# A change to a kernel

A Trainium2 kernel in raw Bass. Each change is traced through the code before it is run; then its result is given, and at the end why.

## The kernel

This version passes the check below. Parts that the changes do not touch are left out, as marked.

~~~python
import numpy as np
import concourse.bass as bass
from concourse import mybir
from contextlib import ExitStack
F32 = mybir.dt.float32
F32R = mybir.dt.float32r
I32 = mybir.dt.int32
U32 = mybir.dt.uint32
ALU = mybir.AluOpType
ACT = mybir.ActivationFunctionType
AX = mybir.AxisListType
P = 128
B, S, D = 8, 100, 512
SK = 722
H, DH = 16, 32
DC = D // P
HPC = P // DH
# ... lines 18 to 41 left out
PARTS = ((0, 0), (0, 1), (1, 0))
MASKED = -1.0e30
SPLIT = ((0, 256), (256, 512), (512, SK))
# ... lines 45 to 47 left out
def piece_ahead(pe, env, what, bank):
    wk, wv, ctx = env.wide_first[0:2], env.wide_first[2:4], env.mid_first
    for c in range(DC):
        for n, m in PARTS:
            first, last_one = c == 0 and (n, m) == PARTS[0], c == DC - 1 and (n, m) == PARTS[-1]
            if what[0] == "k":
                g, (k0, k1) = what[1], SEG[what[2]]
                last = pe.matmul(bank[:, 0:k1 - k0], wk[n][:, c, g * P:(g + 1) * P], ctx[m][:, c, k0:k1],
                                 start=first, stop=last_one)
            else:
                kc = what[1]
                last = pe.matmul(bank[:, :], ctx[n][:, c, kc * P:(kc + 1) * P], wv[m][:, c, :],
                                 start=first, stop=last_one)
# ... lines 61 to 63 left out
def layer_norm(nc, env, loads, inputs=None):
    with ExitStack() as cx:
        def sb(n, s):
            return cx.enter_context(nc.sbuf_tensor(env.name(n), s, F32))
        def sem(n):
            return env.semaphore(n)
        x, xnT, ident = env.x, env.xnT, env.ident
        stats = sb("ln_stats", [S, B, 6])
        mv = sb("ln_mean_var", [S, B, 2])
        std = sb("ln_std", [S, B])
        rstd = sb("ln_rstd", [S, B])
        xn = sb("ln_xn", [S, B, D])
# ... lines 76 to 81 left out
        with nc.Block() as block:
            @block.vector
            def _(dve):
                for t in range(B):
                    if inputs:
                        dve.wait_ge(x_in[t], 16)
                    dve.bn_stats(stats[:, t, :], x[:, t, :]).then_inc(stats_done, 1)
                for t in range(B):
                    dve.wait_ge(stats_done, t + 1)
                    dve.bn_aggr(mv[:, t, :], stats[:, t, :]).then_inc(var_done, 1)
                dve.wait_ge(var_done, B)
                dve.tensor_scalar(stats[:, :, 0], mv[:, :, 1], EPS, None, ALU.add).then_inc(var_done, 1)
                dve.wait_ge(std_done, 1)
                dve.reciprocal(rstd[:, :], std[:, :]).then_inc(rstd_done, 1)
                dve.wait_ge(rstd_done, 1)
                for t in range(B):
                    dve.tensor_scalar(xn[:, t, :], x[:, t, :], mv[:, t, 0:1], rstd[:, t:t + 1],
# ... lines 99 to 107 left out
            def _(act):
# ... lines 109 to 112 left out
                act.activation(std[:, :], stats[:, :, 0], ACT.Sqrt).then_inc(std_done, 1)
# ... lines 114 to 137 left out
def attention(nc, env, layer, masked, w_q, b_q, w_k, b_k, w_v, b_v, w_o, b_o):
    with ExitStack() as cx:
        def sb(n, s, dt=F32):
            return cx.enter_context(nc.sbuf_tensor(env.name(n), s, dt))
        def sem(n):
            return env.semaphore(n)
# ... lines 144 to 149 left out
        ahead = layer == 1
        NS = len(SPLIT)
        high_ready, low_ready = sem("high_ready"), sem("low_ready")
        with ExitStack() as cq:
# ... lines 154 to 157 left out
            else:
                wq, wk_raw, wv_raw = (cq.enter_context(nc.sbuf_tensor(env.name(n), [P, DC, D], F32))
# ... lines 160 to 168 left out
            bo = cq.enter_context(nc.sbuf_tensor(env.name("bo"), [S, D], F32))
            if masked:
                zrow = cq.enter_context(nc.sbuf_tensor(env.name("zrow"), [P, D], F32))
                zrow_done, rows_zeroed = sem("zrow_done"), sem("rows_zeroed")
            with nc.Block() as block:
                @block.sync
                def _(sp):
                    if ahead:
                        sp.dma_start(bq[:, :], b_q).then_inc(wq_in, 16)
                    sp.dma_start(bo[:, :], b_o.broadcast_to([S, D])).then_inc(bo_in, 16)
# ... lines 179 to 188 left out
                def _(pool):
# ... lines 190 to 192 left out
                    pool.tensor_scalar(bo[:, :], bo[:, :], env.gate[0:S, layer:layer + 1], None, ALU.mult)\
                        .then_inc(bo_scaled, 1)
                    pool.wait_ge(bo_scaled, 1)
                    for t in range(B):
                        pool.tensor_tensor(x[:, t, :], x[:, t, :], bo[:, :], ALU.add).then_inc(x_biased, 1)
# ... lines 198 to 210 left out
                def _(dve):
                    dve.wait_ge(wq_in, 16 if ahead else 32)
                    for n in range(2 * DC):
                        m, half = n // 2, n % 2
                        dve.wait_ge(q_mm, n + 1)
                        dve.tensor_scalar(qT[:, m, half * TH:(half + 1) * TH], pq[n % 2][:, :], bq[:, m:m + 1],
                                          float(DH) ** -0.5, ALU.add, ALU.mult).then_inc(q_done, 1)
# ... lines 218 to 221 left out
                        if not ahead and 4 <= n < 4 + NS:
                            k0, k1 = SPLIT[n - 4]
# ... lines 224 to 226 left out
                if not ahead:
                    @block.scalar
                    def _(act):
# ... lines 230 to 233 left out
                        for k0, k1 in SPLIT:
# ... lines 235 to 237 left out
        v = [first_values, sb("v1", [P, KC, D])]
        pTs = sb("pTs", [P, 2, HPC, KC, S])
        kT, kT_place = env.kT, [sb(f"kT_place{n}", [P, DC, SK]) for n in range(2)]
        qb = [[sb(f"qb{p}{part}", [P, DC, S], F32R) for part in ("_high", "_low")] for p in range(2)]
        probs = [sb(f"probs{n}", [S, SK]) for n in range(2 * HPC - 2)] + last_probs
        NG = H // HPC
        less_max, sums = sb("less_max", [S, NG, 2, HPC]), sb("sums", [S, NG, 2, HPC])
# ... lines 245 to 264 left out
        xn, stats, mv, std, rstd = env.xn, env.ln_stats, env.ln_mean_var, env.ln_std, env.ln_rstd
# ... lines 266 to 321 left out
        def make_piece(pe, what, b, first_batch=False):
# ... lines 323 to 326 left out
            pe.wait_ge(low_ready, b * NS + 1 + sum(k1 < end for _, k1 in SPLIT))
            for c in range(DC):
                for x, y in PARTS:
                    first, last_one = c == 0 and (x, y) == PARTS[0], c == DC - 1 and (x, y) == PARTS[-1]
                    if what[0] == "k":
                        m, (k0, k1) = what[1], SEG[what[2]]
                        last = pe.matmul(pk[:, 0:k1 - k0], wk[x][:, c, m * P:(m + 1) * P], ctx[y][:, c, k0:k1],
                                         start=first, stop=last_one)
                    else:
                        kc = what[1]
                        last = pe.matmul(pk[0:keys_of(kc), :], ctx[x][:, c, kc * P:kc * P + keys_of(kc)],
                                         wv[y][:, c, :], start=first, stop=last_one)
# ... lines 339 to 345 left out
        def piece_rest(dve, what, b, p):
            pk = bank_of(what)
            if what[0] == "k":
                m, (k0, k1) = what[1], SEG[what[2]]
                dve.wait_ge(k_high, b * (2 * DC) + K_ORDER.index(what) + 1)
                dve.scalar_tensor_tensor(out=kT[1][:, m, k0:k1], in0=pk[:, 0:k1 - k0], scalar=bk[:, m:m + 1],
                                         in1=kT[0][:, m, k0:k1].bitcast(F32), op0=ALU.add, op1=ALU.subtract)\
# ... lines 353 to 357 left out
        def split_high(act, part):
            k0, k1 = SPLIT[part]
            act.activation(ctx[0][:, :, k0:k1], raw[:, :, k0:k1], ACT.Copy).then_inc(high_ready, 1)
        def split_low(dve, b, part):
            k0, k1 = SPLIT[part]
            dve.wait_ge(high_ready, b * NS + part + 1)
# ... lines 364 to 368 left out
        with nc.Block() as block:
# ... lines 370 to 393 left out
            def _(pool):
# ... lines 395 to 397 left out
                def prepare(b, p, turn):
# ... lines 399 to 408 left out
                    high, low = (qb[p][part][:, :, :] for part in range(2))
# ... lines 410 to 419 left out
            def _(pe):
                def scores(b, p, g, seg, first=False):
# ... lines 422 to 424 left out
                    if not first:
# ... lines 426 to 511 left out
                def body(b, p, left):
# ... lines 513 to 515 left out
                    for h in HALVES:
                        if h < NHALF or left:
                            scores(*at_half(b, p, h))
                        tb, _, tg, late = at_half(b, p, h - 2)
                        turn = h < NHALF + 2 or left
                        _, pieces = beside(b, h)
                        if h % 2 == 0:
                            weighted_values(b, p, h // 2 - 2, left)
# ... lines 524 to 529 left out
                        if h == HALVES[-1]:
                            outputs(b, left)
# ... lines 532 to 543 left out
            def _(dve):
                dve.memset(pt[:, :, :], 0.0).then_inc(pt_clear, 1)
                dve.sem_inc(res_done, 1)
                def maxima(b, p, g, seg):
# ... lines 548 to 554 left out
                    for j in range(HPC):
                        scores, least_of = ps[j][0:S, 0:k1 - k0], less_max[:, g, seg, j:j + 1]
                        if masked:
                            dve.tensor_tensor_reduce(out=scores, in0=scores, in1=madd[p][:, k0:k1], scale=-1.0,
                                                     scalar=3.0e38, op0=ALU.add, op1=ALU.min,
# ... lines 560 to 569 left out
                def factors(b, g):
# ... lines 571 to 573 left out
                    dve.tensor_tensor(factor[:, g, :, :], share[:, g, :, :], sums[:, g, :, :], ALU.mult)\
                        .then_inc(weighed, 1)
                    dve.wait_ge(weighed, n)
                    dve.tensor_tensor(total[:, g, :], factor[:, g, 0, :], factor[:, g, 1, :], ALU.add)\
# ... lines 578 to 589 left out
                def layer_norm_of(t0, t1):
                    part = 1 if t0 else 0
                    dve.wait_ge(res_done, t1 + 1)
                    for t in range(t0, t1):
                        dve.bn_stats(stats[:, t, :], x[:, t, :]).then_inc(stats_done, 1)
                    for t in range(t0, t1):
                        dve.wait_ge(stats_done, t + 1)
                        dve.bn_aggr(mv[:, t, :], stats[:, t, :]).then_inc(var_done, 1)
                    dve.wait_ge(var_done, t1 + part)
                    dve.tensor_scalar(stats[:, t0:t1, 0], mv[:, t0:t1, 1], EPS, None, ALU.add).then_inc(var_done, 1)
                    dve.wait_ge(std_done, part + 1)
                    dve.reciprocal(rstd[:, t0:t1], std[:, t0:t1]).then_inc(rstd_done, 1)
                    dve.wait_ge(rstd_done, part + 1)
                    for t in range(t0, t1):
                        dve.tensor_scalar(xn[:, t, :], x[:, t, :], mv[:, t, 0:1], rstd[:, t:t + 1],
# ... lines 605 to 607 left out
                if ahead:
# ... lines 609 to 628 left out
                    for part in range(NS):
                        split_low(dve, 1, part)
# ... lines 631 to 662 left out
                def body(b, p, left):
                    def residual():
# ... lines 665 to 667 left out
                        dve.scalar_tensor_tensor(out=xb, in0=pp[0:S, :], scalar=env.gate[0:S, layer:layer + 1], in1=xb,
                                                 op0=ALU.mult, op1=ALU.add).then_inc(res_done, 1)
                    for h in HALVES:
# ... lines 671 to 673 left out
                        if h < NHALF or left:
# ... lines 675 to 677 left out
                        if seg == 0 and (h < NHALF + 2 or left):
                            normalised(tg, 2)
                            normalised(tg, 3)
                        if h == NHALF and not left:
# ... lines 682 to 684 left out
                        if seg == 1 and (h < NHALF or left):
# ... lines 686 to 688 left out
                        if seg == 1 and (h < NHALF or left):
# ... lines 690 to 693 left out
                        if left == 2:
                            for part in {10: (0, 1), 11: (2,)}.get(h, ()):
                                split_low(dve, b + 2, part)
# ... lines 697 to 699 left out
            def _(act):
# ... lines 701 to 710 left out
                def exponents(b, g, seg, heads, first=False):
                    k0, k1 = SEG[seg]
                    for j in heads:
                        if not first:
                            act.wait_ge(t_mm, 2 * (b * H + (g * HPC + j - 7)))
                        act.wait_ge(max_ready, b * (2 * H) + ((g * 2 + seg) * HPC + j + 1))
                        act.activation(probs[g % 2 * HPC + j][:, k0:k1], ps[j][0:S, 0:k1 - k0], ACT.Exp,
                                       bias=less_max[:, g, seg, j:j + 1], scale=-1.0 if masked else 1.0,
                                       accum_out=sums[:, g, seg, j:j + 1]).then_inc(exp_done, 1)
# ... lines 720 to 722 left out
                def next_high(b, part):
                    act.wait_ge(ctx_in, b * 16)
                    act.wait_ge(piece_mm, b * NPIECE + (PIECES.index(LAST_READER[part]) + 1 - NPIECE))
                    split_high(act, part)
# ... lines 727 to 764 left out
                def body(b, p, left):
                    for h in HALVES:
# ... lines 767 to 770 left out
                        if h < NHALF + 3 or left:
                            turned(lb, lg, 2 * l_late + 1)
                        active = h < NHALF or left
# ... lines 774 to 785 left out
                        if h < NHALF + 2 or left:
# ... lines 787 to 789 left out
                        if left == 2:
                            for part in {10: (0, 1), 11: (2,)}.get(h, ()):
                                next_high(b + 2, part)
                over_batches(body)
                def roots(t0, t1, part):
                    act.wait_ge(var_done, t1 + part + 1)
                    act.activation(std[:, t0:t1], stats[:, t0:t1, 0], ACT.Sqrt).then_inc(std_done, 1)
# ... lines 797 to 803 left out
def dense_and_route(nc, env, layer, E, K, gate_b, b_up, w_down, b_down):
    swiglu = layer == 0
# ... lines 806 to 808 left out
    with ExitStack() as cx:
        def sb(n, s, dt=F32):
            return cx.enter_context(nc.sbuf_tensor(env.name(n), s, dt))
        def sem(n):
            return env.semaphore(n)
# ... lines 814 to 819 left out
                return [later.enter_context(nc.sbuf_tensor(env.name("after"), s, dt)) for s in shapes]
        if not swiglu:
            env.w_first = before_it(*[[P, 4, 512]] * AHEAD_W, dt=F32)
            hidden_low, wd_low = before_it([P, FC, T], [P, 8, D])
        hT = sb("hT", [P, FC, T])
        wd = [sb("wd", [P, 8, D]), env.wu[:, 2:4, :].rearrange("p c (m n) -> p (c m) n", n=D)]
# ... lines 826 to 837 left out
        if not swiglu:
            rowb, gb = sb("rowb", [P, D]), sb("gb", [P, E])
        ones, before = sb("ones", [P, P]), sb("before", [P, P])
# ... lines 841 to 860 left out
        if swiglu:
            with ExitStack() as later:
                second, *env.xg_first = [later.enter_context(nc.sbuf_tensor(env.name("after"), s, dt)) for s, dt in (
                    ([P, K, 3, NS], F32R), ([P, D], F32), ([P, D], F32))]
# ... lines 865 to 908 left out
        gate = env.gate[:, 2 + layer:3 + layer]
# ... lines 910 to 918 left out
        env.x_in = [sem(f"x_in{p}") for p in range(2 if swiglu else 1)]
        shapes_ready, rows_back, env.sum_begun = sem("shapes_ready"), sem("rows_back"), sem("sum_begun")
# ... lines 921 to 930 left out
        with nc.Block() as block:
            @block.sync
            def _(sp):
                if not swiglu:
                    sp.dma_start(b1[:, :], b_up).then_inc(small_in, 16)
                    sp.dma_start(gb[:, :], gate_b.broadcast_to([P, E])).then_inc(small_in, 16)
                    sp.dma_start(rowb[:, :], b_down.broadcast_to([P, D])).then_inc(small_in, 16)
# ... lines 938 to 941 left out
                x_rows = env.moe_sum[1] if swiglu else env.x_rows
# ... lines 943 to 953 left out
                def begin_sum(t):
# ... lines 955 to 959 left out
                    sp.dma_start(env.moe_sum[0][t * P:t * P + P - new, :], acc[new:P, t, :]).then_inc(env.sum_begun, 16)
# ... lines 961 to 1245 left out
            def _(dve):
# ... lines 1247 to 1265 left out
                else:
                    dve.wait_ge(small_in, 48)
                    link(dve.tensor_tensor(logit[:, :, :], by_tiles, gb[:, :].unsqueeze(1).broadcast_to([P, G, E]),
                                           ALU.add))
# ... lines 1270 to 1273 left out
                if swiglu:
                    link(dve.tensor_scalar(z[:, :], z[:, :], 1.0, None, ALU.add))
# ... lines 1276 to 1278 left out
                link(dve.tensor_reduce(red[:, :], logit[:, :, :], AX.X, ALU.add))
# ... lines 1280 to 1289 left out
                part, n, at = eq[:, :, :, :].rearrange("s t k e -> s t (k e)"), K, 0
                while n > 1:
# ... lines 1292 to 1294 left out
                    link(dve.tensor_tensor(half_sum, part[:, :, 0:n * E], part[:, :, n * E:2 * n * E], ALU.add))
                    part, at = half_sum, at + G * n * E
# ... lines 1297 to 1308 left out
                link(dve.tensor_reduce(red[:, :], top[:, :, 0:K], AX.X, ALU.add))
                if not swiglu:
                    link(dve.tensor_scalar(red[:, :], red[:, :], 1e-9, None, ALU.add))
# ... lines 1312 to 1317 left out
                if swiglu:
                    link(dve.tensor_scalar(full[:, :, :], pos[:, :, :], float(CAP), FULL, ALU.is_ge, ALU.mult))
                    link(dve.tensor_tensor(pos[:, :, :], pos[:, :, :], full[:, :, :], ALU.add))
# ... lines 1321 to 1323 left out
                link(dve.tensor_reduce(tiles[:, :], by_level[:, :, :], AX.X, ALU.add))
                link(dve.tensor_scalar(tiles[:, :], tiles[:, :], 1.0, None, ALU.max))
                link(dve.tensor_tensor_scan(ends[:, :], ones[:, 0:E], tiles[:, :], 0.0, ALU.mult, ALU.add))
                link(dve.tensor_tensor(base[:, :], ends[:, :], tiles[:, :], ALU.subtract))
                link(dve.tensor_scalar(base[:, :], base[:, :], float(P), None, ALU.mult))
                link(dve.tensor_tensor(pos[:, :, :], pos[:, :, :],
                                       base[:, :].unsqueeze(1).broadcast_to([P, G, E]), ALU.add))
                link(dve.tensor_tensor(eq[:, :, :, :], eq[:, :, :, :],
                                       pos[:, :, :].unsqueeze(2).broadcast_to([P, G, K, E]), ALU.mult))
                link(dve.tensor_reduce(posk[:, :, :], eq[:, :, :, :], AX.X, ALU.add))
# ... lines 1334 to 1360 left out
                else:
                    dve.wait_ge(rows_back, 16 * G)
                    for t in range(G):
                        dve.tensor_tensor(acc[:, t, :], acc[:, t, :], rowb[:, :], ALU.add).then_inc(acc_step, 1)
# ... lines 1365 to 1381 left out
                def look_up(r):
# ... lines 1383 to 1385 left out
                    link(dve.tensor_reduce(texp[:, r:r + NR], by_tile[:, :, :], AX.X, ALU.add))
                def tile_tables():
                    link(dve.tensor_scalar(texp[:, :], texp[:, :], float(E - 1), None, ALU.min))
                    link(dve.tensor_copy(env.tile_expert[:, 0:NT], texp[:, :]))
                    if swiglu:
# ... lines 1391 to 1395 left out
                        link(dve.tensor_reduce(turn_of[:, :], by_turn, AX.X, ALU.add))
                        link(dve.scalar_tensor_tensor(out=texp[:, :], in0=turn_of[:, :], scalar=-float(RING),
                                                      in1=texp[:, :], op0=ALU.mult, op1=ALU.add))
# ... lines 1399 to 1402 left out
                    link(dve.tensor_reduce(tcount[:, :], texp[:, 0:NT // step], AX.X, ALU.add))
                    link(dve.tensor_copy(env.tile_count[:, 0:1], tcount[:, :]))
                    link(dve.tensor_scalar(tcount[:, :], tcount[:, :], -1.0, None, ALU.add))
# ... lines 1406 to 1423 left out
                for n in range(NDH * G):
                    t = n % G
                    if not swiglu:
# ... lines 1427 to 1433 left out
                        dve.tensor_tensor(acc[:, t, :], pg[n % 2][:, :], acc[:, t, :], ALU.add)\
                            .then_inc(down_out, 1)
                        if n >= G:
# ... lines 1437 to 1439 left out
                            dve.scalar_tensor_tensor(out=acc[:, t, :], in0=acc[:, t, :], scalar=gate,
                                                     in1=env.x_tiles[:, t, :], op0=ALU.mult, op1=ALU.add).then_inc(gated, 1)
# ... lines 1442 to 1454 left out
                if swiglu:
                    dve.wait_ge(slot_mm, G)
                    link(dve.tensor_scalar(padding[:, :], slot_sums[:, 0, :], 0.0, unused[:, 0:1], ALU.is_equal, ALU.mult))
                    link(dve.scalar_tensor_tensor(out=padding[:, :], in0=slot_sums[:, 0, :], scalar=-1.0,
                                                  in1=padding[:, :], op0=ALU.add, op1=ALU.add))
# ... lines 1460 to 1462 left out
                    link(dve.tensor_tensor(env.slot_weight[:, 0:NS], slot_sums[:, 2, :], padding[:, :], ALU.add))
def experts_swiglu(nc, env, w_expert):
    with ExitStack() as cx:
        def sb(n, s, dt=F32):
            return cx.enter_context(nc.sbuf_tensor(env.name(n), s, dt))
        def sem(n):
            return env.semaphore(n)
        def pb(n, s):
            return cx.enter_context(nc.psum_tensor(env.name(n), s, F32))
        ident = env.ident
        FI = I0 // P
        ring = env.ring
        index_now = [sb(f"index_now{p}", [P, 1], U32) for p in range(2)]
        sum_at = [sb(f"sum_at{p}", [P, 1], U32) for p in range(2)]
        xg = [sb(f"xg{p}", [P, D]) for p in range(2)]
        xT = [sb(f"xT{p}", [P, DC, P]) for p in range(2)]
        sg = [sb(f"sg{p}", [P, I0]) for p in range(2)]
        h = [sb(f"h{p}", [P, I0]) for p in range(2)]
        hT = [sb(f"hT{p}", [P, FI, P]) for p in range(2)]
        y = [sb(f"y{p}", [P, D]) for p in range(2)]
        px, ph = pb("px", [P, DC, P]), pb("ph", [P, 4, P])
        pgu = [pb(f"pgu{p}", [P, 2 * I0]) for p in range(2)]
        pd = [pb(f"pd{p}", [P, D]) for p in range(2)]
        ring_in, w_ready = env.ring_in, sem("w_ready")
        x_in = env.x_in
        added, sum_at_ready = [sem(f"added{p}") for p in range(2)], sem("sum_at_ready")
        index_ready, passed = sem("index_ready"), sem("passed")
        x_mm, x_ready, gu_mm, silu_done, h_ready = sem("x_mm"), sem("x_ready"), sem("gu_mm"), sem("silu_done"), sem("h_ready")
        h_mm, hT_ready, d_mm, y_ready = sem("h_mm"), sem("hT_ready"), sem("d_mm"), sem("y_ready")
# ... lines 1492 to 1497 stand in the diff
        def pairs_of(engine):
            return engine.value_load(env.tile_count[0:1, 0:1], min_val=MIN_PAIRS0, max_val=TILES0 // 2)
        with nc.Block() as block:
            @block.sync
            def _(sp):
                def load(e, n):
                    sp.dma_start(ring[:, n, :, :], w_expert[bass.ds(e, 1), :, :, :].rearrange("a p c n -> (a p) c n"))\
                        .then_inc(ring_in[n], 16)
                def arrived(n, turn):
                    sp.wait_ge(ring_in[n], turn * 16 + 16)
                    sp.sem_inc(w_ready, 1)
                def replace(turn, n):
                    ahead = n + 2
                    arrived(ahead % RING, turn - 1 + ahead // RING)
                    e = turn * RING + (n - RING)
                    at = slice(e, e + 1) if isinstance(e, int) else bass.ds(e, 1)
                    ended = sp.value_load(env.tile_ends[0:1, at], min_val=1, max_val=TILES0)
                    sp.wait_ge(d_mm, ended)
                    load(turn * RING + n, n)
                for n in range(2):
                    arrived(n, 0)
                turns, rest = E0 // RING, E0 % RING
                with sp.Fori(1, turns) as turn:
                    for n in range(RING):
                        replace(turn, n)
                for n in range(rest):
                    replace(turns, n)
                for e in range(E0 - RING + 2, E0):
                    arrived(e % RING, e // RING)
                for n, (there, src) in enumerate(((env.raw_ahead[2], env.ctxT[0]), (env.raw_ahead[0], env.kv_ahead[0]),
                                                  (env.raw_ahead[1], env.kv_ahead[1]))):
                    sp.dma_start(there[:, :, :], src).then_inc(raw_in[n], 16)
# ... lines 1530 to 1535 stand in the diff
                for p in range(2):
                    pool.memset(xg[p][:, :], 0.0).then_inc(x_clear, 1)
                pool.wait_ge(x_clear, 2)
                def fetch(t, p):
                    at = slice(t, t + 1) if isinstance(t, int) else bass.ds(t, 1)
                    pool.tensor_copy(index_now[p][:, :], env.slot_token[:, at]).then_inc(index_ready, 1)
                    pool.wait_ge(index_ready, t + 1)
                    pool.sem_inc(passed, 1)
                    pool.indirect_dma_start(
                        out=xg[p][:, :], out_offset=None, in_=env.xn_rows[:, :],
                        in_offset=bass.IndirectOffsetOnAxis(ap=index_now[p][:, 0:1], axis=0),
                        bounds_check=T - 1, oob_is_err=False).then_inc(x_in[p], 16)
                def fetch_next(i, p):
                    pool.wait_ge(x_mm, i * 2 + (p - 1))
                    pool.sem_inc(passed, 1)
                    pool.wait_ge(x_in[p], i * 16)
                    pool.sem_inc(passed, 1)
                    fetch(i * 2 + p, p)
                pool.sem_inc(index_ready, 2)
                def add_rows(i, p, first=False):
                    t = i * 2 + p
                    at = slice(t, t + 1) if isinstance(t, int) else bass.ds(t, 1)
                    if not first:
                        pool.wait_ge(added[p], i * 16)
                        pool.sem_inc(passed, 1)
# ... lines 1561 to 1563 left out
                    pool.wait_ge(y_ready, t + 3)
                    pool.sem_inc(passed, 1)
                    pool.indirect_dma_start(
                        out=env.moe_sum[p][:, :], in_=y[p][:, :], in_offset=None, compute_op=ALU.add,
                        out_offset=bass.IndirectOffsetOnAxis(ap=sum_at[p][:, 0:1], axis=0),
                        bounds_check=T - 1, oob_is_err=False).then_inc(added[p], 16)
                for p in range(2):
                    fetch(2 + p, p)
                pool.wait_ge(env.sum_begun, 16 * G)
                pool.sem_inc(passed, 1)
                pool.wait_ge(env.x_out, 16 * B)
                pool.sem_inc(passed, 1)
                for p in range(2):
                    fetch_next(2, p)
                    add_rows(0, p, True)
                with pool.Fori(3, n_pairs + 1) as i:
                    for p in range(2):
                        fetch_next(i, p)
                        add_rows(i - 2, p)
                last = last_pair_of(pool)
                for p in range(2):
                    add_rows(last, p)
                pool.drain()
                for p in range(2):
                    pool.wait_ge(added[p], n_pairs * 16)
# ... lines 1589 to 1594 stand in the diff
                def rows_turned(p, arrived, rows=xg):
                    pe.wait_ge(x_in[p], arrived)
                    for c in range(DC):
                        last = pe.transpose(px[:, c, :], rows[p][:, c * P:(c + 1) * P], ident[:, :])
                    last.then_inc(x_mm, 1)
                def weights(t, row):
                    at = slice(t, t + 1) if isinstance(t, int) else bass.ds(t, 1)
                    place = pe.value_load(env.tile_buffer[0:1, at], min_val=0, max_val=RING - 1)
                    return [ring[:, bass.ds(place, 1), row + n, :].rearrange("p a n -> p (a n)")
                            for n in range(DC if row == 0 else FI)]
                def gate_up(t, p, between):
                    at = slice(t, t + 1) if isinstance(t, int) else bass.ds(t, 1)
                    e = pe.value_load(env.tile_expert[0:1, at], min_val=0, max_val=E0 - 1)
                    wgu = weights(t, 0)
                    pe.wait_ge(w_ready, e + 1)
                    pe.wait_ge(x_ready, t + 1)
                    for c in range(DC):
                        if c == DC // 2:
                            between()
                        last = pe.matmul(pgu[p][:, :], xT[p][:, c, :], wgu[c], start=c == 0, stop=c == DC - 1)
                    last.then_inc(gu_mm, 1)
                def hidden_turned(t, p):
                    pe.wait_ge(h_ready, t + 1)
                    for f in range(FI):
                        last = pe.transpose(ph[:, f, :], h[p][:, f * P:(f + 1) * P], ident[:, :])
# ... lines 1620 to 1627 left out
                def tile(t, i, p, first):
                    gate_up(t, p, lambda: None if first else hidden_turned(t - 1, 1 - p))
                    rows_turned(1 - p, (i + p) * 16 + 16, env.xg_first if first else xg)
                    if not first:
# ... lines 1632 to 1640 left out
                pe.wait_ge(ahead_low, len(SPLIT) + 1)
# ... lines 1642 to 1644 left out
            def _(act):
                n_pairs = pairs_of(act)
                act.sem_inc(y_ready, 2)
                def row_out(t, i, p, first=False):
                    act.wait_ge(d_mm, t + 1)
                    if not first:
# ... lines 1651 to 1667 left out
                def context_high(part):
                    k0, k1 = SPLIT[part]
# ... lines 1670 to 1684 left out
            def _(dve):
# ... lines 1686 to 1695 left out
                def tile(t, p, first):
                    if not first:
# ... lines 1698 to 1713 left out
                def context_low(part):
                    k0, k1 = SPLIT[part]
                    dve.wait_ge(ctx_high, part + 1)
                    dve.tensor_tensor(env.mid_first[1][:, :, k0:k1], env.raw_ahead[2][:, :, k0:k1],
                                      env.mid_first[0][:, :, k0:k1].bitcast(F32), ALU.subtract).then_inc(ahead_low, 1)
# ... lines 1719 to 1726 left out
                for n in range(2):
                    dve.wait_ge(w_high, n + 1)
                    dve.tensor_tensor(env.wide_first[2 * n + 1][:, :, :], env.raw_ahead[n][:, :, :],
                                      env.wide_first[2 * n][:, :, :].bitcast(F32), ALU.subtract).then_inc(ahead_low, 1)
def experts_gelu(nc, env, w_chunks, b_up, b_down):
    with ExitStack() as cx:
        def sb(n, s, dt=F32):
            return cx.enter_context(nc.sbuf_tensor(env.name(n), s, dt))
        def sem(n):
            return env.semaphore(n)
# ... lines 1737 to 1744 left out
        b1, b2 = sb("b1", [P, I1]), sb("b2", [P, D])
        index_now, xg, x_in = env.index_first[0], env.xg_first[0], env.x_in[0]
        xT = [sb(f"xT{part}", [P, DC, P], F32R) for part in ("_high", "_low")]
        WS, WS_DOWN = (0, 1, 2, 1), {1: 0, 2: 2}
        ws = [[sb(f"ws{n}{part}", [P, 4, 512], F32R) for part in ("_high", "_low")] for n in range(3)]
# ... lines 1750 to 1754 left out
        hs = [sb(f"hs{part}", [P, 2, FQ, P], F32R) for part in ("_high", "_low")]
        y, yb = sb("y", [P, D]), sb("yb", [P, D])
# ... lines 1757 to 1761 left out
        pd = pb("pd", [P, D])
# ... lines 1763 to 1776 left out
        with nc.Block() as block:
            @block.sync
            def _(sp):
                for e in range(E1):
# ... lines 1781 to 1798 left out
                    load(b2[:, :], b_down[e:e + 1, :].broadcast_to([P, D]), b2_in, y_ready, e and ended + 1)
            @block.gpsimd
            def _(pool):
# ... lines 1802 to 1810 left out
                def add_rows(t, very_first=False):
# ... lines 1812 to 1820 left out
                    pool.indirect_dma_start(
                        out=env.moe_sum[0][:, :], in_=y[:, :], in_offset=None, compute_op=ALU.add,
# ... lines 1823 to 1953 left out
            def _(dve):
# ... lines 1955 to 1977 left out
                def add_bias(t, q):
# ... lines 1979 to 1981 left out
                    dve.tensor_tensor(hb[q % 2][:, :], pu[q % 2][:, :], b1[:, q * 512:(q + 1) * 512], ALU.add)\
# ... lines 1983 to 1986 left out
                        .then_inc(hs_ready, 1)
                def tile(t, very_first=False):
                    e = expert_of(dve, t)
                    dve.wait_ge(b1_in, e * 16 + 16)
                    add_bias(t, 0)
                    add_bias(t, 1)
                    split_low(t, 3)
                    add_bias(t, 2)
                    split_down_low(t, 1)
                    hidden_low(t, 1)
                    add_bias(t, 3)
                    split_down_low(t, 2)
                    hidden_low(t, 2)
                    split_low(t + 1, 1)
                    x_low_out(t + 1)
                    split_low(t + 1, 0)
                    split_low(t + 1, 2)
                    dve.wait_ge(b2_in, e * 16 + 16)
                    dve.wait_ge(down_mm, t * NQ + 2 * NQ)
                    dve.tensor_tensor(yb[:, :], pd[:, :], b2[:, :], ALU.add).then_inc(y_biased, 1)
                    dve.wait_ge(y_biased, t + 1)
                    if not very_first:
                        dve.wait_ge(added, t * 16)
                    at = slice(t, t + 1) if isinstance(t, int) else bass.ds(t, 1)
                    dve.tensor_scalar(y[:, :], yb[:, :], env.slot_weight[:, at], None, ALU.mult).then_inc(y_ready, 1)
# ... lines 2012 to 2017 stand in the diff
            return cx.enter_context(nc.sbuf_tensor(env.name(n), s, dt))
        def sem(n):
# ... lines 2020 to 2035 stand in the diff
        made, k_high, k_out, v_out = sem("made"), sem("k_high"), sem("k_out"), sem("v_out")
        K_AHEAD, V_AHEAD = ([w for w in MADE_AHEAD if w[0] == kind] for kind in "kv")
        def bank_of(what):
            return pk[MADE_AHEAD.index(what) % NB]
# ... lines 2040 to 2046 stand in the diff
            def _(pe):
                for i, what in enumerate(MADE_AHEAD[EARLY:], EARLY):
                    if i >= NB:
                        read = MADE_AHEAD[i - NB]
                        pe.wait_ge(*((k_out, K_AHEAD.index(read) + 1) if read[0] == "k" else (v_out, V_AHEAD.index(read) + 1)))
                    piece_ahead(pe, env, what, bank_of(what)).then_inc(made, 1)
                for t in range(B):
                    pe.wait_ge(xn_done, t + 1)
                    if t >= 2:
                        pe.wait_ge(copied, t - 1)
                    for c in range(DC):
                        last = pe.transpose(pT[t % 2][:, c, :], xn[:, t, c * P:(c + 1) * P], ident[0:S, 0:S])
                    last.then_inc(turned, 1)
            @block.scalar
            def _(act):
                def roots():
                    act.wait_ge(var_done, B + 1)
                    act.activation(std[:, :], stats[:, :, 0], ACT.Sqrt).then_inc(std_done, 1)
                for i, what in enumerate(MADE_AHEAD):
                    if i == len(MADE_AHEAD) - 2:
                        roots()
                    if i >= EARLY:
                        act.wait_ge(made, i + 1 - EARLY)
                    if what[0] == "k":
                        g, (k0, k1) = what[1], SEG[what[2]]
                        act.activation(kT[0][:, g, k0:k1], bank_of(what)[:, 0:k1 - k0], ACT.Identity, bias=bk[:, g:g + 1])\
                            .then_inc(k_high, 1)
                    else:
                        act.activation(v0[:, what[1], :], bank_of(what)[:, :], ACT.Copy).then_inc(v_out, 1)
                for t in range(B):
                    act.wait_ge(turned, t + 1)
                    act.activation(xnT[:, :, t * S:(t + 1) * S], pT[t % 2][:, :, :], ACT.Copy).then_inc(copied, 1)
            @block.vector
            def _(dve):
                def keys_low(n):
                    g, (k0, k1) = K_AHEAD[n][1], SEG[K_AHEAD[n][2]]
                    dve.wait_ge(k_high, n + 1)
                    dve.scalar_tensor_tensor(out=kT[1][:, g, k0:k1], in0=bank_of(K_AHEAD[n])[:, 0:k1 - k0],
                                             scalar=bk[:, g:g + 1], in1=kT[0][:, g, k0:k1].bitcast(F32),
                                             op0=ALU.add, op1=ALU.subtract).then_inc(k_out, 1)
                for t in range(B):
# ... lines 2088 to 2094 stand in the diff
                    dve.bn_aggr(mv[:, t, :], stats[:, t, :]).then_inc(var_done, 1)
                dve.wait_ge(var_done, B)
                dve.tensor_scalar(stats[:, :, 0], mv[:, :, 1], EPS, None, ALU.add).then_inc(var_done, 1)
                dve.wait_ge(std_done, 1)
                dve.reciprocal(rstd[:, :], std[:, :]).then_inc(rstd_done, 1)
                dve.wait_ge(rstd_done, 1)
                for t in range(B):
                    dve.tensor_scalar(xn[:, t, :], x[:, t, :], mv[:, t, 0:1], rstd[:, t:t + 1],
                                      ALU.subtract, ALU.mult).then_inc(xn_done, 1)
                keys_low(6)
                keys_low(7)
def program(nc, a, out):
    env = Env()
    count = [0]
    def name(n):
        count[0] += 1
        return f"{n}_{count[0]}"
    env.name = name
    held = []
    def semaphore(n):
# ... lines 2115 to 2120 stand in the diff
        nc.all_engine_barrier()
    env.ctxT, env.mask = a["ctxT"], a["mask"]
    env.xn_rows = nc.dram_tensor("xn_rows", [TOKEN_ROWS, D], F32).ap()
    env.moe_sums = [nc.dram_tensor(f"moe_sum{n}", [MOE_ROWS, D], F32).ap() for n in range(2)]
    env.x_rows = nc.dram_tensor("x_rows", [T, D], F32).ap()
    slot_table = nc.dram_tensor("slot_table", [SLOTS1 + G * P * K1, 2], F32).ap()
    with ExitStack() as cx:
        def sb(n, s, dt=F32):
            return cx.enter_context(nc.sbuf_tensor(n, s, dt))
        with nc.sbuf_tensor("hidden_high", [P, 8, T], F32R) as hidden_high, nc.sbuf_tensor("last_high", [P, 1, D], F32R) as last_high:
            env.hidden_high, env.last_high = hidden_high, last_high
        with nc.sbuf_tensor("x_tiles", [P, G, D], F32) as x_tiles:
            env.x_tiles = x_tiles
        env.x = sb("x", [S, B, D])
        with nc.sbuf_tensor("after_xnT", [P, K0, 3, SLOTS0 // P], F32R) as after_xnT:
            env.after_xnT = [after_xnT]
        env.xnT, env.ident = sb("xnT", [P, DC, T]), sb("ident", [P, P])
        env.gate = sb("gate", [P, 4])
        env.inputs = (a["x"], a["g_xattn"], a["g_ffn"])
        def first(side, *shapes):
            with ExitStack() as cx:
                return [cx.enter_context(nc.sbuf_tensor(name("first"), s, dt, side=side)) for s, dt in shapes]
        env.mid_first = first("left", *[([P, DC, SK], F32R)] * 2)
        weights = [([P, DC, D], F32R)] * 4
        attends = first("right", *weights, ([P, DC, D], F32), ([P, DC, T], F32), ([P, KC, D], F32),
                        ([P, DC, S], F32), *[([S, SK], F32)] * 2)
        env.wide_first, env.wide_later = attends[0:4], attends[4:]
        kept = first("left", ([P, 2 * DC * SK], F32), *[([P, DC], F32)] * 3, ([P, KC, D], F32),
                     ([P, 2, HPC, KC, S], F32), *[([P, DC, SK], F32R)] * 2, *[([P, DC, D], F32)] * 2, ([P, DC, SK], F32))
        env.kT, env.raw_ahead = kept[6:8], kept[8:11]
        env.wq_ahead, env.bk_ahead = first("left", ([P, 2 * DC * SK + 5232], F32), ([P, DC, D], F32), ([P, DC], F32))[1:]
        env.kv_ahead = [a[f"l1_{n}"] for n in ("wk", "wv", "bk", "wq")]
        def attend(layer):
            pre = f"l{layer}_"
            attention(nc, env, layer, layer == 0, *(a[pre + n] for n in ("wq", "bq", "wk", "bk", "wv", "bv", "wo", "bo")))
        def routing_tables(layer, held_here):
            def table(n, s, dt=F32):
                return held_here.enter_context(nc.sbuf_tensor(f"{n}{layer}", s, dt))
# ... lines 2159 to 2161 left out
            env.index_first = [table(f"index_first{p}_", [P, 1], U32) for p in range(2 if layer == 0 else 1)]
            if layer == 1:
                env.xg_first = [table("xg_first", [P, D])]
            env.slot_token, env.slot_weight = table("slot_token", [P, SLOTS0 // P], U32), table("slot_weight", [P, SLOTS0 // P])
        def layer_of(layer, dense_args, experts):
            EX = E0 + 1 if layer == 0 else E1
            NM = 2 if layer == 0 else 1
            env.wu, *rest = first("right", ([P, DC, 2048], F32), *[([P, DC, T], F32R)] * 2, *[([P, DC, NM, P], F32R)] * 3,
                                 ([P, G, EX - 1 if layer == 0 else EX], F32R))
            env.xs, env.ws, env.chosen_r = rest[0:2], rest[2:5], rest[5]
            env.down_low, env.down_high, env.late_high, env.late_down_high = first(
                "right", *[([P, 8, D], F32R)] * 2, ([P, 8, T], F32R), ([P, 7, D], F32R))
            env.w_chunks = a["l1_ew"]
            with nc.sbuf_tensor(f"mid{layer}", [P, 2 * DC * SK], F32) as mid, ExitStack() as held_here:
                env.mid = mid
                env.xn, env.acc_tiles = (mid[rows, 0:n * D].rearrange("s (t n) -> s t n", n=D)
                                         for rows, n in ((slice(0, S), B), (slice(0, P), G)))
                at = [B * D]
                def behind(rows, *shape):
                    n = int(np.prod(shape))
                    at[0] += n
                    piece = mid[0:rows, at[0] - n:at[0]]
                    return piece.rearrange("p (a b) -> p a b", b=shape[1]) if len(shape) == 2 else piece
                env.wg = behind(P, DC, EX)
                env.ln_stats, env.ln_mean_var = behind(S, B, 6), behind(S, B, 2)
                env.ln_std, env.ln_rstd = behind(S, B), behind(S, B)
                env.spare = mid[0:1, at[0]:2 * DC * SK]
                env.gate_in, env.up_in, env.rows_out = semaphore("gate_in"), semaphore("up_in"), semaphore("rows_out")
                pre = f"l{layer}_"
                env.gate_w, env.w_up = a[pre + "gate"], a[pre + "up"]
                with ExitStack() as until_experts:
                    right = held_here if layer == 0 else until_experts
                    env.ring = right.enter_context(nc.sbuf_tensor(f"ring{layer}", [P, RING, DC + I0 // P, D], F32, side="right"))
                    if layer == 0:
                        env.ring_in = [semaphore(f"ring_in{n}") for n in range(RING)]
# ... lines 2197 to 2202 stand in the diff
                    combine_and_normalise(nc, env)
        env.moe_sum, env.w_expert = env.moe_sums[0:2], a["l0_ew"]
        layer_of(0, (E0, K0, None, None, a["l0_down"], None), lambda: experts_swiglu(nc, env, a["l0_ew"]))
        env.slot_table, env.moe_sum = slot_table, [out.rearrange("b s n -> (b s) n")]
        layer_of(1, (E1, K1, a["l1_gate_b"], a["l1_up_b"], a["l1_down"], a["l1_down_b"]),
                 lambda: experts_gelu(nc, env, a["l1_ew"], a["l1_eb1"], a["l1_eb2"]))
def lay_out(i):
    def rows(w):
        w = np.asarray(w)
        s = w.shape
        return np.ascontiguousarray(np.moveaxis(w.reshape(*s[:-2], s[-2] // P, P, s[-1]), -3, -2))
    def col(b):
        b = np.asarray(b)
        return np.ascontiguousarray(np.swapaxes(b.reshape(*b.shape[:-1], -1, P), -1, -2))
    def row(b):
        return np.ascontiguousarray(np.asarray(b).reshape(1, -1))
    i = {k: np.asarray(v) for k, v in i.items()}
    o = {"x": i["x"], "ctxT": rows(i["ctx_1024"].transpose(0, 2, 1)), "mask": i["mask_Bx1xSxS2_ik0"].reshape(B, S, SK),
         "g_xattn": row(i["g_xattn"]), "g_ffn": row(i["g_ffn"])}
    for n, m in (("wq", "w_q"), ("wk", "w_k"), ("wv", "w_v"), ("wo", "w_out")):
        o["l0_" + n] = rows(i["L0_xattn_" + m].T)
    for n, m in (("wq", "Wq"), ("wk", "Wk"), ("wv", "Wv"), ("wo", "Wo")):
        o["l1_" + n] = rows(i["L1_xattn_" + m])
    for n, m0, m1 in (("bq", "b_q", "bq"), ("bk", "b_k", "bk"), ("bv", "b_v", "bv")):
        o["l0_" + n], o["l1_" + n] = col(i["L0_xattn_" + m0]), col(i["L1_xattn_" + m1])
    o["l0_bo"], o["l1_bo"] = row(i["L0_xattn_b_out"]), row(i["L1_xattn_bo"])
# ... lines 2229 to 2236 left out
    w2 = rows(i["L1_ffn_ew2"]).reshape(E1, P, I1 // 512, 4, D).transpose(0, 2, 1, 3, 4)
# ... lines 2238 to 2240 left out
def kernel(**inputs):
# ... lines 2242 to 2245 left out
    aps = {n: nc.dram_tensor("in_" + n, v.shape, mybir.dt.from_np(v.dtype), kind="ExternalInput").ap()
           for n, v in arrays.items()}
    out = nc.dram_tensor("out", (B, S, D), F32, kind="ExternalOutput").ap()
# ... lines 2249 to 2251 left out
~~~

## The check

Each version is built for the chip and then run in the instruction-level simulator with its race detector on. The run must end, and the outputs must be finite and agree with the reference within bounds. A version can fail by a data race, a semaphore race, a deadlock, NaN or inf, wrong values, a read of memory that it has not written, or a refusal by the build. The simulator fills memory that was never written with NaN and refuses most reads of bytes that still belong to an earlier tile. The race detector takes semaphore waits and drains, with what follows from them, as order. Queue order serves between TensorE's matmuls and transposes, except in the row-tile case below; on another engine it does not order a compute instruction's write after an earlier compute instruction's read, whatever the distance. It also counts as data races, when nothing orders them, two engines on one PSUM bank and 32-partition quadrant, reads included; two matmuls from different row tiles of one tiling mode into one bank and quadrant; and two Pool instructions in which different Q7 cores both read or both write the same 16 partitions, the cores being counted from each operand's start partition. A wait on an engine's compute instruction covers its earlier compute instructions. Most reads of SBUF or PSUM bytes last written under another tensor's name are refused, padding included.

## Change 1, to the kernel above

~~~diff
--- before.py
+++ after.py
@@ -1492,6 +1492,7 @@
         x_clear = sem("x_clear")
         raw_in, rest_in = [sem(f"raw_in{n}") for n in range(3)], sem("rest_in")
         ctx_high, w_high, ahead_low = sem("ctx_high"), sem("w_high"), sem("ahead_low")
+        sums_made = sem("sums_made")
         env.early_banks = [pb(f"pk{n}", [P, 512]) for n in range(EARLY)]
         def last_pair_of(engine):
             return engine.value_load(env.tile_count[0:1, 1:2], min_val=MIN_PAIRS0 - 1, max_val=TILES0 // 2 - 1)
@@ -1530,6 +1531,10 @@
                 sp.dma_start(env.bk_ahead[:, :], env.kv_ahead[2]).then_inc(rest_in, 16)
                 sp.dma_start(env.wq_ahead[:, :, :], env.kv_ahead[3]).then_inc(rest_in, 16)
                 sp.wait_ge(rest_in, 32)
+                sp.wait_ge(ahead_low, len(SPLIT) + 1)
+                sp.wait_ge(sums_made, 1)
+                for part, sums in zip(env.sums_first, env.moe_sum):
+                    sp.dma_start(part[:, 0, :], sums[0:S, :]).then_inc(env.sums_in[0], 16)
             @block.gpsimd
             def _(pool):
                 n_pairs = pairs_of(pool)
@@ -1589,6 +1594,7 @@
                     pool.sem_inc(passed, 1)
                     pool.wait_ge(x_in[p], n_pairs * 16 + 16)
                     pool.sem_inc(passed, 1)
+                pool.sem_inc(sums_made, 1)
             @block.tensor
             def _(pe):
                 n_pairs = pairs_of(pe)
@@ -2012,6 +2018,8 @@
                 tile(0, True)
                 with dve.Fori(1, n_tiles) as t:
                     tile(t)
+SUMS_PLACES = (("moe0", [S, B, D]), ("stats", [S, B, 6]), ("mean_var", [S, B, 2]), ("std", [S, B]), ("rstd", [S, B]),
+               ("place_of_ahead", [P, 9088]), ("moe1", [S, B, D]))
 def combine_and_normalise(nc, env):
     with ExitStack() as cx:
         def sb(n, s, dt=F32):
@@ -2020,16 +2028,14 @@
             return env.semaphore(n)
         x, xnT, ident = env.x, env.xnT, env.ident
         kT, v0, bk = env.kT, env.wide_later[2], env.bk_ahead
-        moe = [sb("moe0", [S, B, D])]
-        stats, mv, std, rstd = sb("stats", [S, B, 6]), sb("mean_var", [S, B, 2]), sb("std", [S, B]), sb("rstd", [S, B])
-        place_of_ahead = sb("place_of_ahead", [P, 9088])
-        moe.append(sb("moe1", [S, B, D]))
+        moe0, stats, mv, std, rstd, place_of_ahead, moe1 = [sb(n, shape) for n, shape in SUMS_PLACES]
+        moe = [moe0, moe1]
         xn = moe[0]
         NB = 4
         pk = env.early_banks + [cx.enter_context(nc.psum_tensor(env.name(f"pk{n}"), [P, 512], F32))
                                 for n in range(EARLY, NB)]
         pT = [cx.enter_context(nc.psum_tensor(env.name(f"pT{n}"), [P, DC, S], F32)) for n in range(2)]
-        sums_in = [sem(f"sums_in{t}") for t in range(B)]
+        sums_in = env.sums_in
         x_done, stats_done, var_done = sem("x_done"), sem("stats_done"), sem("var_done")
         std_done, rstd_done, xn_done = sem("std_done"), sem("rstd_done"), sem("xn_done")
         turned, copied = sem("turned"), sem("copied")
@@ -2040,7 +2046,7 @@
         with nc.Block() as block:
             @block.sync
             def _(sp):
-                for t in range(B):
+                for t in range(1, B):
                     for part, sums in zip(moe, env.moe_sum):
                         sp.dma_start(part[:, t, :], sums[t * S:(t + 1) * S, :]).then_inc(sums_in[t], 16)
             @block.tensor
@@ -2088,7 +2094,8 @@
                     if t < 6:
                         keys_low(t)
                     dve.wait_ge(sums_in[t], 16 * len(moe))
-                    dve.tensor_tensor(x[:, t, :], moe[0][:, t, :], moe[1][:, t, :], ALU.add).then_inc(x_done, 1)
+                    sums = [part[:, t, :] for part in (env.sums_first if t == 0 else moe)]
+                    dve.tensor_tensor(x[:, t, :], sums[0], sums[1], ALU.add).then_inc(x_done, 1)
                     dve.wait_ge(x_done, t + 1)
                     dve.bn_stats(stats[:, t, :], x[:, t, :]).then_inc(stats_done, 1)
                     dve.wait_ge(stats_done, t + 1)
@@ -2115,6 +2122,7 @@
         held.append(nc.alloc_semaphore(name(n)))
         return held[-1]
     env.semaphore = semaphore
+    env.sums_in = [nc.alloc_semaphore(name(f"sums_in{t}")) for t in range(B)]
     def clear_semaphores():
         nc.clear_and_free_semaphores(held)
         held.clear()
@@ -2197,6 +2205,9 @@
                     attend(layer)
                     routing_tables(layer, held_here)
                     dense_and_route(nc, env, layer, *dense_args)
+                if layer == 0:
+                    sums_places = first("left", *[(shape, F32) for _, shape in SUMS_PLACES])
+                    env.sums_first = [sums_places[0], sums_places[-1]]
                 experts()
                 if layer == 0:
                     clear_semaphores()
~~~

### Trace

1. The diff, hunk by hunk.
- Hunk 1: new semaphore `sums_made` in `experts_swiglu`.
- Hunk 2: the sync queue, after `rest_in`, waits on `ahead_low` and `sums_made`, then loads rows `0:S` of both `env.moe_sum` tensors into `env.sums_first[.][:, 0, :]`, adding 16 each to `env.sums_in[0]`.
- Hunk 3: GpSimd ends with `pool.sem_inc(sums_made, 1)`.
- Hunk 4: `SUMS_PLACES` lists seven names and shapes.
- Hunk 5: `combine_and_normalise` allocates from that list; `sums_in = env.sums_in`.
- Hunk 6: its load loop runs t = 1..7.
- Hunk 7: the add for t = 0 reads `env.sums_first`.
- Hunk 8: eight `sums_in` semaphores allocated outside `held`.
- Hunk 9: `first("left", ...)` over `SUMS_PLACES`, just before `experts()`; `sums_first` is the first and last of them.

2. Hunks 4 and 5. The old order was moe0, stats, mean_var, std, rstd, place_of_ahead, moe1, with the same shapes. The new order is identical, so the addresses in `combine_and_normalise` are unchanged.

3. Semaphore `sums_in`. It is outside `held`, so `clear_semaphores()` between the experts and the combine leaves it alone. For t = 0: two DMAs of 16 give 32, and `dve.wait_ge(sums_in[t], 16 * len(moe))` asks for 32, the full count. For t = 4 and t = 7: two DMAs in the combine, again 32. The combine runs only under `if layer == 0`, so each is used once. These eight semaphores now live throughout; the total cannot be formed from the printed lines.

4. The DRAM source. Are the scatter-adds finished? GpSimd ends with `pool.drain()`, `pool.wait_ge(added[p], n_pairs * 16)` for p = 0, 1, and then `sem_inc(sums_made, 1)`. `add_rows` runs for pair 0, for pairs 1..n_pairs−2 in the loop, and for `last`: n_pairs DMAs per p, so n_pairs·16 is the full count. The earlier writes of `begin_sum` are covered by `pool.wait_ge(env.sum_begun, 16 * G)`. `sp.wait_ge(sums_made, 1)` is met by a single increment, and the source is ordered.

5. Names. The DMA writes `sums_first[k][:, 0, :]` and the add for t = 0 reads the same handles. `moe[1][:, 0, :]` is never read now. `xn = moe[0]`, and `xn[:, 0, :]` is written by `tensor_scalar` behind the chain `x_done`, `stats_done`, `var_done`, `rstd_done`, after the add has read those bytes. The transposes then read it under the name moe0. No foreign-name read arises in the combine.

6. Where does the destination lie? `first` frees its tensors on return, so `sums_places` starts at the same left level as the tensors that `experts_swiglu` allocates next, and as those of the combine. In elements from the level L0 at which `mid_first` and `kept` were placed:
- `mid` takes 2·4·722 = 5776.
- The routing tables follow, of size r; lines 2159 to 2161 are left out. So L1 = L0 + 5776 + r.
- `sums_first[0][:, 0, :]` covers L1 + 0..512 on partitions 0..99.
- `sums_first[1]` starts after 4096 + 48 + 16 + 8 + 8 + 9088 = 13264, so it covers L1 + 13264..13776.

7. First destination against the experts' tensors. From L1: `index_now` twice and `sum_at` twice (one word each plus any padding), then `xg0` with 512 elements. So the 512 elements cover the four index words and most of `xg0`. Among the accesses to those:
- `index_now[p]` is read by the gather and `xg[p]` written by it. There are gathers per p: the first from the earlier phase, then i = 1..n_pairs, giving n_pairs + 1 in all. GpSimd waits `x_in[p] >= n_pairs * 16 + 16`, which equals (n_pairs + 1)·16, the full count. Covered by `sums_made`.
- `sum_at[p]` is read by the scatters, covered by `added`.
- `xg[0]` is read by TensorE in `rows_turned`.

8. TensorE's last read of `xg0`. In `tile(t, i, p)`, `rows_turned(1 - p, (i + p) * 16 + 16, ...)` turns the rows of tile t + 1. For the last tile, t = 2·n_pairs − 1, i = n_pairs − 1, p = 1, it reads `xg[0]` at count n_pairs·16 + 16, the look-ahead gather. Is that read ordered before the new DMA? The last `add_rows` waits `y_ready >= t + 3`, with `y_ready` started at 2, so it needs `row_out(t)`, which waits `d_mm >= t + 1`. `tile(t)` runs `hidden_turned(t - 1)` inside `gate_up`, so the hidden transpose and the down product of tile t are issued after `tile(t)`'s `rows_turned`. A wait on a TensorE instruction covers its earlier ones. The chain d_mm, y_ready, added, sums_made therefore orders the transposes of `xg0` before the load.

9. Second destination. The experts' own tensors: xg 1024, xT 1024, y 1024, and sg, h, hT of 2·I0 each; `pgu` of 2·I0 in one bank bounds I0 at 256, so about 4608 in all, well below 13264. What else lies at L0 + 19040 + r .. 19552 + r? The list `kept` from L0:
- 5776, three of 4, then 6·512 = 3072 (KC = 6 for 722 keys), then 2·4·6·100 = 4800: 13660, before any padding, as are the offsets below.
- `kT[0]` 13660..16548, `kT[1]` 16548..19436.
- `raw_ahead[0]` 19436..21484, `raw_ahead[1]` 21484..23532, `raw_ahead[2]` 23532..26420.
- `wq_ahead` starts at 5776 + 5232 = 11008 and ends at 13056.

For any r under about 1900, the range 19040 + r..19552 + r reaches into `raw_ahead[0]`, since its end exceeds 19436 even at r = 0. That tensor holds the raw key weights. `kT[1]` is written only in the combine, and the combine's own moe1 already sat at this address beside it, which puts r at 396 or more, so the range lies wholly in `raw_ahead[0]`.

10. Readers of `raw_ahead[0]`. VectorE, n = 0: `dve.wait_ge(w_high, n + 1)`, then `tensor_tensor(env.wide_first[1], env.raw_ahead[0], ...)` with `then_inc(ahead_low, 1)`. The high copy that signals `w_high` reads it before that. Count of `ahead_low`: `context_low` for three parts gives 1..3, n = 0 gives 4, n = 1 gives 5. The calls of `context_low` are left out, but they stand before the final loop. The new wait is `len(SPLIT) + 1` = 4, which is the increment of the n = 0 subtraction, and TensorE uses the same value for the key pieces, which need `wide_first[0:2]` and the context. All increments come from VectorE, so value 4 names one instruction. The read of `raw_ahead[0]` and, through `w_high`, the high copy are finished before the overwrite. `raw_ahead[1]`, still possibly being read, starts at 21484, beyond the range.

11. Deadlock and legality. The new waits stand after every load of the sync queue, so nothing they depend on is issued later. Both DMAs are plain fp32 copies of [100, 512] from DRAM to SBUF. The add takes two SBUF inputs from partition 0. The placeholder allocation equals what the combine already allocates at that level.

12. Weighing. No fault was found. The riskiest new access is the load into `sums_first[1]` over `raw_ahead[0]`, closed by `sp.wait_ge(ahead_low, len(SPLIT) + 1)`; the load over `xg0` is closed by `sp.wait_ge(sums_made, 1)`. The remaining doubt is the semaphore total and the unprinted table sizes. The version is expected to pass.

Verdict before the run: it passes the check (chance of passing: 80 in 100).

### Result

The version passed the check.

## Why change 1 passed

A near version read memory that it had not written, or went out of bounds:

~~~text
RuntimeError: Attempt to read data for sbuf tensor moe0_341 (id: 183) accessed memory that's potentially conflicting with
  - first_286 (line 2149, 
~~~

From that version to this one:

~~~diff
--- before.py
+++ after.py
@@ -2095,5 +2095,6 @@
                         keys_low(t)
                     dve.wait_ge(sums_in[t], 16 * len(moe))
-                    dve.tensor_tensor(x[:, t, :], moe[0][:, t, :], moe[1][:, t, :], ALU.add).then_inc(x_done, 1)
+                    sums = [part[:, t, :] for part in (env.sums_first if t == 0 else moe)]
+                    dve.tensor_tensor(x[:, t, :], sums[0], sums[1], ALU.add).then_inc(x_done, 1)
                     dve.wait_ge(x_done, t + 1)
                     dve.bn_stats(stats[:, t, :], x[:, t, :]).then_inc(stats_done, 1)
~~~

The change moves the load of batch 0's two sums into the end of `experts_swiglu`. There the DMA writes the placeholder tensors made by `first("left", ...)`, and the combine's own loop now starts at `range(1, B)`. So `moe0[:, 0, :]` and `moe1[:, 0, :]` are no longer loaded under their own names.

The deciding rule comes from the check and the message: most reads of bytes last written under another tensor's name are refused. The near version kept `moe[0][:, t, :]` as the input for t = 0, and its read of `moe0_341` was refused as conflicting with `first_286`, a tensor of the `first` helper, likely `sums_first[0]`. That same add passed in the original kernel because `for t in range(B)` had loaded batch 0 under the names moe0 and moe1.

The line `sums = [part[:, t, :] for part in (env.sums_first if t == 0 else moe)]` reads through the handles the DMA wrote. The later read of `xn[:, 0, :]` is legal because `tensor_scalar` first writes it as moe0.

Ordering holds through `sp.wait_ge(sums_made, 1)`, `sp.wait_ge(ahead_low, len(SPLIT) + 1)`, and `sums_in[0]` reaching 32, allocated outside `held`. Whether the near version would compute correctly on a chip is not run.

The trace in hindsight. Step 5 decided it: the DMA and the add for t = 0 use the same handles. Step 12 ranked the overwrites as riskiest and did not name that read.

Step 9 is false in "`kT[1]` is written only in the combine": `piece_rest` in `attention` also writes `kT[1][:, m, k0:k1]`. Before any padding, the offsets recount correctly: 13264, 13660, 19436, 21484.

Step 8 rested on left-out calls of `tile`, the down product and the `y_ready` increment. Step 9 inferred r ≥ 396 from the place of moe1 beside `kT[1]`, because the tables are not printed, and its "lies wholly in `raw_ahead[0]`" also needs r of at most about 1932, which that lower bound does not give. Step 10 rested on the left-out high copy and `context_low` calls.

The pass settles the semaphore total and shows no race on `xg0` or `raw_ahead` in the simulator; it does not give r.

To carry over. When a load is moved into an earlier phase through a placeholder tensor at the same address, check that the first later read uses the placeholder's handle, and that the later tensor's own name is written before it is read.
